# A change to a kernel

A Trainium2 kernel in raw Bass. Each change is traced through the code before it is run; then its result is given, and at the end why.

## The inputs

From the reference program:

~~~python
kernel_name = 'mk_macaron_d1_jaxref_r8_068b1b'
_drawn_inputs = setup_inputs
def setup_inputs(seed: int=0):
    np.random.seed(seed)
    _w = jnp.asarray
    def _L0_attn_setup():
        import jax, jax.numpy as jnp
        import numpy as np
        HEADS = 16
        PHI = (1.0 + np.sqrt(5.0)) / 2.0
        def phi_bias(L):
            pos = jnp.arange(L, dtype=jnp.float32) * PHI % 1.0
            dist = jnp.abs(pos[:, None] - pos[None, :])
            return jnp.log(jnp.exp(-dist) + 1e-08)
        key = jax.random.key(seed)
        k1, k2, k3, k4 = jax.random.split(key, 4)
        B, L, D = (2, 256, 128)
        x = jax.random.normal(k1, (B, L, D), dtype=jnp.float32)
        w_qkv = jax.random.normal(k2, (D, 3 * D), dtype=jnp.float32) * D ** (-0.5)
        w_proj = jax.random.normal(k3, (D, D), dtype=jnp.float32) * D ** (-0.5)
        b_proj = jax.random.normal(k4, (D,), dtype=jnp.float32) * 0.01
        return {'x': x, 'w_qkv': w_qkv, 'w_proj': w_proj, 'b_proj': b_proj}
    _L0_attn_in = _L0_attn_setup()
    def _L0_ffn_setup():
        import jax, jax.numpy as jnp
        import numpy as np
        DIM = 128
        HIDDEN = 512
        E = 8
        B, S = (2, 512)
        key = jax.random.key(seed)
        ks = jax.random.split(key, 8)
        sd = 1.0 / np.sqrt(DIM)
        sh = 1.0 / np.sqrt(HIDDEN)
        return {'x': jax.random.normal(ks[0], (B, S, DIM), dtype=jnp.float32), 'router_w': jax.random.uniform(ks[1], (DIM, E), jnp.float32, -sd, sd), 'router_b': jax.random.uniform(ks[2], (E,), jnp.float32, -sd, sd), 'w1': jax.random.uniform(ks[3], (E, DIM, 2 * HIDDEN), jnp.float32, -sd, sd), 'b1': jax.random.uniform(ks[4], (E, 2 * HIDDEN), jnp.float32, -sd, sd), 'w2': jax.random.uniform(ks[5], (E, HIDDEN, DIM), jnp.float32, -sh, sh), 'b2': jax.random.uniform(ks[6], (E, DIM), jnp.float32, -sh, sh)}
    _L0_ffn_in = _L0_ffn_setup()
    _d = {'L0_attn_x': _L0_attn_in['x'], 'L0_attn_w_qkv': _L0_attn_in['w_qkv'], 'L0_attn_w_proj': _L0_attn_in['w_proj'], 'L0_attn_b_proj': _L0_attn_in['b_proj'], 'L0_ffn_router_w': _L0_ffn_in['router_w'], 'L0_ffn_router_b': _L0_ffn_in['router_b'], 'L0_ffn_w1': _L0_ffn_in['w1'], 'L0_ffn_b1': _L0_ffn_in['b1'], 'L0_ffn_w2': _L0_ffn_in['w2'], 'L0_ffn_b2': _L0_ffn_in['b2']}
    _x0 = _d['L0_attn_x']
    _d['L0_attn_x'] = jax.random.normal(jax.random.fold_in(jax.random.key(seed), 1), (4, 1024, 128), dtype=_x0.dtype)
    del _x0
    return _d
def setup_inputs(seed=0):
    import zlib
    import numpy as np
    out = dict(_drawn_inputs(seed))
    spreads = {}
    factors = {'L0_attn_b_proj': 3.85, 'L0_ffn_b1': 3.219}
    for name, (base, spread) in spreads.items():
        noise = np.random.default_rng([zlib.crc32(name.encode()), seed]).standard_normal(out[name].shape)
        drawn = base * np.exp(spread * noise) if base else spread * noise
        out[name] = jnp.asarray(drawn.astype(out[name].dtype))
    for name, factor in factors.items():
        out[name] = (out[name] * factor).astype(out[name].dtype)
    return out
~~~

## The kernel

This version passes the check below. Parts that the changes do not touch are left out, as marked.

~~~python
from contextlib import ExitStack
import concourse.bass as bass
from concourse import mybir
P = 128
D = 128
B, L = 4, 1024
NTOK = B * L
NT = NTOK // P
HEADS, DH = 16, 8
NHEAD = B * HEADS
E, HID = 8, 512
ET = NT + E - 1
MAGIC = float(3 << 29)
MAGIC2 = float(3 << 30)
MIDDLE = NTOK // 2
CT = 8
CHUNKS = NT // CT
# ... lines 18 to 23 left out
HALF = 512
# ... lines 25 to 47 left out
AX = mybir.AxisListType
# ... lines 49 to 52 left out
C_ID, C_TRI, C_ONE, C_IOTA, C_CARRY, C_TILE = 0, 128, 256, 384, 392, 464
C_DUMP = C_TILE + ET
C_MASK = C_DUMP + 1
C_SLOT = C_MASK + E
C_DIAG = C_SLOT + 2 * ET
C_END = C_DIAG + KT * P
M_OFF, M_COL, M_VAL = 0, OFFS * 2, OFFS * 2 + KCOLS * CT
M_END = M_VAL + NT
class Mem:
# ... lines 62 to 67 left out
    def sem(self, name):
        return self.ctx.enter_context(self.nc.semaphore(name))
def store_rows(eng, d, g, n):
    to = d.stored[g.turn][0:NTOK].rearrange("(p t) r -> p t r", p=P)
    eng.dma_start(to[:, 4 * n:4 * n + 4, :], g.xn[:, 4 * n:4 * n + 4, :]).then_inc(g.s_put, 16)
# ... lines 73 to 76 left out
def store_empty(eng, d, g):
    eng.dma_start(d.stored[g.turn][NTOK:, :], d.padding).then_inc(g.s_put, 16)
def load_rows(pool, d, g, i):
    pool.indirect_dma_start(
        out=g.xs[:, i % XBUF, :], out_offset=None, in_=d.stored[g.turn],
        in_offset=bass.IndirectOffsetOnAxis(ap=g.idx[:, i:i + 1], axis=0)).then_inc(g.s_xs[i % XBUF], 16)
def load_first_rows(pool, d, g):
    pool.wait_ge(g.s_put, 16 * (NT // 4 + 1))
    pool.wait_ge(g.s_idx, 1)
    for i in range(XBUF - 1):
        load_rows(pool, d, g, i)
class Plan:
    def __init__(self, m, tag, counts):
        self.near, self.pad, self.start, self.mine = (m.sb(f"{n}_{tag}", [P, E + 1]) for n in
                                                      ("near", "pad", "start", "mine"))
        self.at = m.sb(f"at_{tag}", [P, 1])
        self.before, self.eidf = m.sb(f"before_{tag}", [P, ET, E]), m.sb(f"eidf_{tag}", [P, ET])
        self.slot = m.sb(f"slot_{tag}", [P, 2, ET], F16)
        self.above, self.none = m.sb(f"above_{tag}", [P, ET]), m.sb(f"none_{tag}", [P, ET])
        self.s_cnt, self.s_slot, self.s_ids = (m.sem(f"s_{n}_{tag}") for n in ("cnt", "slot", "ids"))
        self.counts = counts
class Router:
    def __init__(self, nc, m, tag, g, psL, table):
        def sb(name, shape, dt=F32):
            return m.sb(f"{name}_{tag}", shape, dt)
        self.v, self.g, self.psL = nc.vector, g, psL
        self.logit_, self.eq_, self.row_ = (sb(n, [P, 2, CT, E]) for n in ("logit", "eq", "row"))
        self.hot_, self.upto = sb("hot", [P, 2, E, CT + 1]), sb("upto", [P, 2, E, CT + 1])
        self.hot16_ = sb("hot16", [P, 2, E, CT], F16)
        self.best_, self.pick_, self.rank_, self.near_ = (sb(n, [P, 2, CT]) for n in ("best", "pick", "posr", "near8"))
        self.off_, self.col_ = (sb(n, [P, 2, CT], F16) for n in ("off", "col"))
        self.onek = sb("onek", [P, 2, KCOLS, CT], F16)
        self.named = sb("named", [P, 2, KCOLS, CT], F16)
        self.hot_off = sb("hot_off", [P, 2, CT // 2, OFFS, 2], F16)
        self.hot_col = sb("hot_col", [P, 2, KCOLS, E, CT], F16)
        self.copy = sb("table", [P, OFFS], F16)
        self.table = table
        self.s_hot, self.s_in, self.s_copy = (m.sem(f"s_{n}_{tag}") for n in ("hots", "table", "tcopy"))
        self.iota = g.const[:, C_IOTA:C_IOTA + E].unsqueeze(1).to_broadcast([P, CT, E])
    def logits(self, c):
        s = c % 2
        return self.v.tensor_tensor(self.logit_[:, s],
                                    self.psL[c % len(self.psL)][:, 0:CT * E].rearrange("p (j e) -> p j e", e=E),
                                    self.g.br[:].unsqueeze(1).to_broadcast([P, CT, E]), ALU.add)
    def best(self, c):
        return self.v.tensor_reduce(self.best_[:, c % 2], self.logit_[:, c % 2], AX.X, ALU.max)
    def equal(self, c):
        s = c % 2
        return self.v.tensor_tensor(self.eq_[:, s], self.logit_[:, s],
                                    self.best_[:, s].unsqueeze(2).to_broadcast([P, CT, E]), ALU.is_equal)
    def number(self, c):
        return self.v.tensor_tensor(self.eq_[:, c % 2], self.eq_[:, c % 2], self.iota, ALU.mult)
    def pick(self, c):
        return self.v.tensor_reduce(self.pick_[:, c % 2], self.eq_[:, c % 2], AX.X, ALU.min)
    def hot(self, c):
        s = c % 2
        return self.v.tensor_tensor(self.hot_[:, s, :, 1:CT + 1].rearrange("p e j -> p j e"), self.iota,
                                    self.pick_[:, s].unsqueeze(2).to_broadcast([P, CT, E]), ALU.is_equal)
    def carry(self, c):
        s = c % 2
        if c == 0:
            return self.v.memset(self.hot_[:, s, :, 0], 0.0)
        return self.v.tensor_copy(self.hot_[:, s, :, 0], self.upto[:, 1 - s, :, CT])
    def hot16(self, c):
        s = c % 2
        return self.v.tensor_tensor(self.hot16_[:, s].rearrange("p e j -> p j e"), self.iota,
                                    self.pick_[:, s].unsqueeze(2).to_broadcast([P, CT, E]), ALU.is_equal)
    def scan(self, c):
        s = c % 2
        return self.v.tensor_tensor_scan(
            self.upto[:, s].rearrange("p e j -> p (e j)"), self.g.const[:, C_CARRY:C_CARRY + (CT + 1) * E],
            self.hot_[:, s].rearrange("p e j -> p (e j)"), 0.0, ALU.mult, ALU.add)
    def row(self, c):
        s = c % 2
        return self.v.tensor_tensor(self.row_[:, s], self.hot_[:, s, :, 1:CT + 1].rearrange("p e j -> p j e"),
                                    self.psL[c % len(self.psL)][:, CT * E:2 * CT * E].rearrange("p (j e) -> p j e", e=E), ALU.mult)
    def rank(self, c):
        return self.v.tensor_reduce(self.rank_[:, c % 2], self.row_[:, c % 2], AX.X, ALU.add)
    def near(self, c):
        return self.v.tensor_scalar(self.near_[:, c % 2], self.rank_[:, c % 2], -float(OFFS - 1) / 2, MAGIC2,
                                    ALU.add, ALU.add)
    def split(self, c):
        s = c % 2
        self.v.tensor_scalar(self.col_[:, s], self.near_[:, s], -MAGIC2, None, ALU.add)
        return self.v.scalar_tensor_tensor(out=self.off_[:, s], in0=self.near_[:, s], scalar=-MAGIC2,
                                           in1=self.rank_[:, s], op0=ALU.add, op1=ALU.subtract)
    def one_column(self, c):
        s = c % 2
        return self.v.tensor_tensor(self.onek[:, s],
                                    self.g.marks[:, M_COL:M_COL + KCOLS * CT].rearrange("p (k j) -> p k j", j=CT),
                                    self.col_[:, s].unsqueeze(1).to_broadcast([P, KCOLS, CT]), ALU.is_equal)
    def name(self, c):
        s = c % 2
        value = self.g.marks[:, M_VAL + c * CT:M_VAL + (c + 1) * CT]
        return self.v.tensor_tensor(self.named[:, s], self.onek[:, s],
                                    value.unsqueeze(1).to_broadcast([P, KCOLS, CT]), ALU.mult)
    def mark_rows(self, c, lo=0, hi=CT):
        s = c % 2
        pairs = [P, (hi - lo) // 2, OFFS, 2]
        return self.v.tensor_tensor(self.hot_off[:, s, lo // 2:hi // 2],
                                    self.g.marks[:, M_OFF:M_OFF + OFFS * 2].rearrange("p (o b) -> p o b", b=2)
                                    .unsqueeze(1).to_broadcast(pairs),
                                    self.off_[:, s, lo:hi].rearrange("p (a b) -> p a b", b=2).unsqueeze(2)
                                    .to_broadcast(pairs), ALU.is_equal)
    def mark_columns(self, c, lo=0, hi=CT):
        s = c % 2
        part = [P, KCOLS, E, hi - lo]
        return self.v.tensor_tensor(self.hot_col[:, s, :, :, lo:hi],
                                    self.named[:, s, :, lo:hi].unsqueeze(2).to_broadcast(part),
                                    self.hot16_[:, s, :, lo:hi].unsqueeze(1).to_broadcast(part), ALU.mult)
    def place_last(self, dve, c):
        h = CT // 2
        dve.wait_ge(self.s_in, c - 1)
        self.one_column(c)
        self.mark_rows(c, 0, h)
        dve.drain()
        self.name(c)
        self.mark_rows(c, h, CT)
        dve.drain()
        self.mark_columns(c, 0, h).then_inc(self.s_hot, 1)
        self.mark_columns(c, h, CT).then_inc(self.s_hot, 1)
        dve.drain()
def use_group(nc, pe, r, xT, n):
    s, at = n // 2 % len(r.psL), n % 2 * 4 * E
    for j in range(4):
        last = nc.tensor.matmul(r.psL[s][:, at + j * E:at + (j + 1) * E], xT[:, n % 2, j * D:(j + 1) * D],
                                r.g.wr[:], start=True, stop=True)
    return last
def rank_chunk(nc, pe, r, c):
    s, at = c % 2, CT * E
    out = r.psL[c % len(r.psL)][:, at:at + CT * E].rearrange("p (j e) -> p j e", e=E)
    nc.tensor.matmul(out, r.g.const[:, C_TRI:C_TRI + P],
                     r.hot_[:, s, :, 1:CT + 1].rearrange("p e j -> p j e"), start=True, stop=False)
    return nc.tensor.matmul(out, r.g.const[:, C_ONE:C_ONE + P],
                            r.upto[:, s, :, 0:CT].rearrange("p e j -> p j e"), start=False, stop=True)
def count_tokens(nc, pe, r, p):
    last = nc.tensor.matmul(p.counts[:, 0:E], r.g.const[:, C_ONE:C_ONE + P], r.upto[:, (CHUNKS - 1) % 2, :, CT],
                            start=True, stop=True)
    last.then_inc(p.s_cnt, 1)
def enter_chunk(nc, pe, r, c):
    pe.wait_ge(r.s_hot, c + 1)
    for j in range(CT):
        if c == CHUNKS - 1 and j == CT // 2:
            pe.wait_ge(r.s_hot, c + 2)
        last = nc.tensor.matmul(r.table, r.hot_col[:, c % 2, :, :, j].rearrange("p k e -> p (k e)"),
                                r.hot_off[:, c % 2, j // 2, :, j % 2], start=(c == 0 and j == 0),
                                stop=(c == CHUNKS - 1 and j == CT - 1), skip_group_check=True)
    last.then_inc(r.s_in, 1)
def copy_table(nc, act, r):
    act.wait_ge(r.s_in, CHUNKS)
    nc.scalar.copy(r.copy[:], r.table).then_inc(r.s_copy, 1)
def pick_tokens(nc, pe, p, r, ids):
    pe.wait_ge(r.s_copy, 1)
    pe.wait_ge(p.s_slot, 1)
    for h in range(2):
        last = nc.tensor.matmul(ids, r.copy[:, h * P:(h + 1) * P], p.slot[:, h, :], start=(h == 0), stop=(h == 1))
    last.then_inc(p.s_ids, 1)
def plan_tiles(nc, dve, g, p, ids):
    dve.wait_ge(p.s_cnt, 1)
    nc.vector.tensor_scalar(p.near[:, 0:E], p.counts[:, 0:E], float(P - 1) / 2, MAGIC, ALU.add, ALU.add)
    nc.vector.memset(p.pad[:, 0:1], 0.0)
    dve.drain()
    nc.vector.tensor_scalar(p.pad[:, 1:E + 1], p.near[:, 0:E], -MAGIC, None, ALU.add)
    dve.drain()
    nc.vector.tensor_tensor_scan(p.start[:], g.const[:, C_ONE:C_ONE + E + 1], p.pad[:], 0.0, ALU.mult, ALU.add)
    dve.drain()
    nc.vector.tensor_tensor(p.mine[:, 0:E], p.start[:, 0:E], g.const[:, C_MASK:C_MASK + E], ALU.mult)
    dve.drain()
    nc.vector.tensor_reduce(p.at[:], p.mine[:, 0:E], AX.X, ALU.add)
    dve.drain()
    nc.vector.tensor_scalar(p.slot[:], g.const[:, C_SLOT:C_SLOT + 2 * ET].rearrange("p (h i) -> p h i", i=ET),
                            p.at[:], None, ALU.is_equal).then_inc(p.s_slot, 1)
    nc.vector.tensor_tensor(p.before[:], p.start[:, 1:E + 1].unsqueeze(1).to_broadcast([P, ET, E]),
                            g.const[:, C_TILE:C_TILE + ET].unsqueeze(2).to_broadcast([P, ET, E]), ALU.is_le)
    dve.drain()
    nc.vector.tensor_reduce(p.eidf[:], p.before[:], AX.X, ALU.add)
    dve.drain()
    nc.vector.tensor_scalar(g.eid[:], p.eidf[0:1, :], float(E - 1), None, ALU.min)
    dve.wait_ge(p.s_ids, 1)
    nc.vector.tensor_scalar(p.above[:], ids, 0.0, -1.0, ALU.is_gt, ALU.mult)
    nc.vector.tensor_scalar(p.none[:], ids, 0.0, g.const[:, C_DUMP:C_DUMP + 1], ALU.is_equal, ALU.mult)
    dve.drain()
    nc.vector.scalar_tensor_tensor(out=p.above[:], in0=ids, scalar=float(MIDDLE), in1=p.above[:],
                                   op0=ALU.add, op1=ALU.add)
    dve.drain()
    nc.vector.tensor_tensor(g.idx[:], p.above[:], p.none[:], ALU.add).then_inc(g.s_idx, 1)
    dve.drain()
def ready_first_tile(nc, dve, g):
    dve.wait_ge(g.s_w, 16 * (2 * E + 1))
    e = dve.value_load(g.eid[0:1, 0:1], min_val=0, max_val=E - 1)
    nc.vector.tensor_copy(g.w1s[:, 0, :], g.w1[:, bass.ds(e * W1, W1)])
def halve_bias(nc, act, g):
    act.wait_ge(g.s_w, 16 * (2 * E + 1))
    nc.scalar.mul(g.b2, g.b2, 0.5)
def run_up(nc, pe, g, r):
    for _ in range(RUNUP):
        nc.tensor.matmul(r.table, g.const[:, C_ONE:C_ONE + P], g.const[:, 0:OFFS], start=True, stop=True)
def phase_first(nc, d, g):
    groups = NT // 4
    with ExitStack() as ctx:
        m = Mem(nc, ctx)
        def sem(name):
            return m.sem(f"s_{name}_first")
# ... lines 280 to 283 left out
        stats, mv = sb("stats", [P, CHUNKS, CT, 6]), sb("mv", [P, CHUNKS, CT, 2])
        var, std, rstd, less = (sb(n, [P, CHUNKS, CT]) for n in ("var", "std", "rstd", "less"))
        xT = sb("xT", [P, 2, HALF])
        psT, psL = banks("psT", 2), banks("psL", CHUNKS)
        psI = m.ps("psI_first", [P, HALF])
        s_var, s_std, s_rs, s_xn, s_xa, s_tp, s_xT, s_used = (
            sem(n) for n in ("var", "std", "rs", "xn", "xa", "tp", "xT", "used"))
        s_upto, s_rank, s_small, s_marks, s_again, s_fill = (
            sem(n) for n in ("upto", "rank", "small", "marks", "again", "fill"))
        xq, fill = sb("xq", [P, 4 * EARLY, D]), sb("fill", [P, OFFS])
        xn, xt = g.xn, g.xt
        s_src = {n: sem(f"src{n}") for n in (0, 1, 2, 4, 6)}
        router = Router(nc, m, "first", g, psL, psI[:, 0:OFFS])
        plan = Plan(m, "first", m.ps("psC_first", [P, HALF]))
# ... lines 298 to 300 left out
        def live(c):
            return 0 <= c < CHUNKS
        def load_x(eng, n, count):
            eng.dma_start(xt[:, 4 * n:4 * (n + count), :],
                          d.x[:, n * HALF:(n + count) * HALF].rearrange("p (j d) -> p j d", d=D))\
                .then_inc(s_src[n], 16)
        def load_early(eng, n, count):
            eng.dma_start(xq[:, 4 * n:4 * (n + count), :].rearrange("p j d -> p (j d)"),
# ... lines 309 to 312 left out
        def _(sp):
            load_early(sp, 0, 1)
            load_early(sp, 1, 1)
            sp.dma_start(g.const[:, 0:C_DIAG], d.const[:, 0:C_DIAG]).then_inc(s_small, 16)
            load_early(sp, 2, 2)
            load_x(sp, 4, 2)
            load_x(sp, 6, 2)
            sp.dma_start(g.marks[:], d.marks).then_inc(s_marks, 16)
            sp.dma_start(xt[:, 0:EARLY * 4, :], d.x[:, 0:EARLY * HALF].rearrange("p (j d) -> p j d", d=D))\
                .then_inc(s_again, 16)
            store_empty(sp, d, g)
            for n in range(groups):
                load_first_layer(sp, d, g, n)
                load_second_layer(sp, d, g, n)
                if n == 0:
                    sp.wait_ge(s_again, 16)
                    sp.wait_ge(s_xn, 1)
                else:
                    sp.wait_ge(s_xa, n)
                store_rows(sp, d, g, n)
            sp.dma_start(g.b2, d.b2.partition_broadcast(P)).then_inc(g.s_w, 16)
        @block.gpsimd
        def _(pool):
            nc.gpsimd.memset(fill[:], 0.0).then_inc(s_fill, 1)
            load_first_rows(pool, d, g)
        @block.vector
        def _(dve):
            def statistics(c, lo=0, hi=CT):
                for j in range(lo, hi):
                    nc.vector.bn_stats(stats[:, c, j, :], x_of(CT * c + j))
            def aggregate(c, lo=0, hi=CT):
                for j in range(lo, hi):
                    nc.vector.bn_aggr(mv[:, c, j, :], stats[:, c, j, :])
            def variance(c, lo=0, hi=CT):
                nc.vector.tensor_scalar(var[:, c, lo:hi], mv[:, c, lo:hi, 1], LN_EPS, None, ALU.add)\
                    .then_inc(s_var, 1)
            def inverse(c, count, lo=0, hi=CT):
                dve.wait_ge(s_std, count)
                nc.vector.reciprocal(rstd[:, c, lo:hi], std[:, c, lo:hi])
                dve.drain()
                nc.vector.scalar_tensor_tensor(out=less[:, c, lo:hi], in0=mv[:, c, lo:hi, 0], scalar=-1.0,
                                               in1=rstd[:, c, lo:hi], op0=ALU.mult, op1=ALU.mult).then_inc(s_rs, 1)
            def normalise_first():
                for j in range(4):
                    last = nc.vector.tensor_scalar(xn[:, j, 0:D], x_of(j), mv[:, 0, j, 0:1], rstd[:, 0, j:j + 1],
                                                   ALU.subtract, ALU.mult)
# ... lines 359 to 370 left out
            variance(0, 4, 8)
            normalise_first()
            inverse(0, 2, 4, 8)
            for c in (1, 2):
                dve.wait_ge(s_src[2 * c], 16)
                statistics(c)
                dve.drain()
                aggregate(c)
                dve.drain()
                variance(c)
                if c == 1:
                    inverse(1, 3)
            dve.wait_ge(s_small, 3 * 16)
            for t in range(0, CHUNKS + 1):
                choose, place = live(t), live(t - 1)
                if choose:
                    dve.wait_ge(s_used, 2 * t + 2)
                    router.logits(t)
                if place:
                    dve.wait_ge(s_rank, t)
                    router.row(t - 1)
                dve.drain()
                if choose:
                    router.best(t)
                if place:
                    router.rank(t - 1)
                if t == 0:
                    inverse(2, 4)
                dve.drain()
                if choose:
                    router.equal(t)
                if place:
                    router.near(t - 1)
                if t == 0:
                    dve.wait_ge(s_src[6], 16)
                    statistics(3)
                dve.drain()
                if choose:
                    router.number(t)
                if place:
                    router.split(t - 1)
                if t == 0:
                    aggregate(3)
                dve.drain()
                if choose:
                    router.pick(t)
                if t == CHUNKS:
                    router.place_last(dve, t - 1)
                    break
                if place:
                    if t == 1:
                        dve.wait_ge(s_marks, 16)
                    router.one_column(t - 1)
                if t == 0:
                    variance(3)
                dve.drain()
                if choose:
                    router.hot(t)
                    router.carry(t)
                    router.hot16(t)
                if place:
                    router.name(t - 1)
                dve.drain()
                if choose:
                    router.scan(t).then_inc(s_upto, 1)
                if t == 1:
                    inverse(3, 5)
                if place:
                    if t >= 3:
                        dve.wait_ge(router.s_in, t - 2)
                    router.mark_rows(t - 1)
                    router.mark_columns(t - 1).then_inc(router.s_hot, 1)
                dve.drain()
            plan_tiles(nc, dve, g, plan, ids)
            ready_first_tile(nc, dve, g)
        @block.tensor
        def _(pe):
            def unread(count, bank):
                for _ in range(count):
                    nc.tensor.matmul(bank[:, 0:OFFS], fill[:, 0:P], fill[:], start=True, stop=True)
            pe.wait_ge(s_fill, 1)
            unread(7, plan.counts)
            pe.wait_ge(s_small, 3 * 16)
            def turn(n):
                if n == 0:
                    pe.wait_ge(s_xn, 1)
                else:
                    pe.wait_ge(s_xa, n)
                if n >= 2:
                    pe.wait_ge(s_xT, n - 1)
                for j in range(4):
                    last = nc.tensor.transpose(psT[n % 2][:, j * D:(j + 1) * D], xn[:, 4 * n + j, 0:D], g.ident)
                last.then_inc(s_tp, 1)
                unread(1, plan.counts)
            def use(n):
                pe.wait_ge(s_xT, n + 1)
                use_group(nc, pe, router, xT, n).then_inc(s_used, 1)
                if n < groups - 1:
                    unread(1, plan.counts)
# ... lines 470 to 474 left out
            def rank(c):
                pe.wait_ge(s_upto, c + 1)
                rank_chunk(nc, pe, router, c).then_inc(s_rank, 1)
            logits(0)
            logits(1)
            rank(0)
            logits(2)
            rank(1)
            logits(3)
            rank(2)
# ... lines 485 to 487 left out
            rank(3)
            count_tokens(nc, pe, router, plan)
# ... lines 490 to 494 left out
            pick_tokens(nc, pe, plan, router, ids)
            run_up(nc, pe, g, router)
        @block.scalar
        def _(act):
# ... lines 499 to 512 left out
            def root_of(c, count, lo=0, hi=CT):
                act.wait_ge(s_var, count)
                nc.scalar.activation(std[:, c, lo:hi], var[:, c, lo:hi], ACT.Sqrt).then_inc(s_std, 1)
# ... lines 516 to 522 left out
            for c in range(1, CHUNKS):
# ... lines 524 to 526 left out
                if c + 1 < CHUNKS:
# ... lines 528 to 532 left out
            nc.scalar.activation(warm[:], g.const[0:1, 0:1], ACT.Sigmoid)
def phase_attend(nc, d, g):
    groups = NT // 4
    with ExitStack() as ctx:
# ... lines 537 to 549 left out
        s_src = [m.sem(f"s_src{n}_attend") for n in range(5)]
        s_var, s_std, s_xn, s_tp, s_xT = (m.sem(f"s_{n}_attend") for n in ("var", "std", "xn", "tp", "xT"))
        s_prep, s_qk, s_vp, s_v = (m.sem(f"s_{n}_attend") for n in ("prep", "qk", "vp", "v"))
        s_hi, s_less1, s_mid, s_less2, s_lo = (
            m.sem(f"s_{n}_attend") for n in ("hi", "less1", "mid", "less2", "lo"))
# ... lines 555 to 566 left out
        def _(sp):
# ... lines 568 to 585 left out
        def _(pool):
            for n in range(groups):
                pool.wait_ge(s_xn, n + 1)
                rows = x[:, 4 * n:4 * n + 4, :]
                nc.gpsimd.tensor_tensor(rows, rows, g.bproj[:].unsqueeze(1).to_broadcast([P, 4, D]), ALU.add)
        @block.vector
        def _(dve):
            nc.vector.tensor_scalar(minus[:], g.ident, -1.0, None, ALU.mult).then_inc(s_prep, 1)
            nc.vector.tensor_scalar(g.wqkv[:, 0:D], g.wqkv[:, 0:D], float(DH) ** -0.5, None, ALU.mult)\
                .then_inc(s_prep, 1)
            def maximum(n):
                dve.wait_ge(s_s, n + 1)
                nc.vector.tensor_reduce(g.nmax[0][:, ORDER[n]:ORDER[n] + 1], psM[:], AX.XY, ALU.max,
                                        negate=True).then_inc(s_max, 1)
            for t in range(-2, groups):
                n, s = t + 1, (t + 1) % 2
                if live(n):
                    if n >= 2:
                        dve.wait_ge(s_tp, n - 1)
                    for j in range(4):
                        last = nc.vector.tensor_scalar(
                            xn[:, s, j * D:(j + 1) * D], x[:, 4 * n + j, :],
                            mv[:, s, j, 0:1], rstd[:, s, j:j + 1], ALU.subtract, ALU.mult)
                    last.then_inc(s_xn, 1)
                n, s = t + 2, t % 2
                if live(n):
# ... lines 612 to 618 left out
                    nc.vector.tensor_scalar(var[:, s, :], mv[:, s, :, 1], LN_EPS, None, ALU.add)\
# ... lines 620 to 640 left out
        def _(pe):
# ... lines 642 to 702 left out
        def _(act):
# ... lines 704 to 727 left out
def phase_experts(nc, d, g, tag):
    to = d.results[tag]
    with ExitStack() as ctx:
# ... lines 731 to 742 left out
        S = {n: m.sem(f"s_{n}{tag}") for n in
             ("xt", "xsT", "w1s", "h", "sig", "hid", "xb", "yp", "y")}
        s_st = [m.sem(f"s_st{tag}{s}") for s in range(2)]
        block = ctx.enter_context(nc.Block(no_gpsimd_drain=True))
        T = ET
        def steps(eng, step):
# ... lines 749 to 755 left out
        def _(sp):
            if tag == "a":
                sp.dma_start(g.const[:, C_DIAG:], d.const[:, C_DIAG:]).then_inc(g.s_later, 16)
# ... lines 759 to 763 left out
        def _(pool):
# ... lines 765 to 782 left out
        def _(pe):
# ... lines 784 to 816 left out
        def _(dve):
            def expert(i):
                return dve.value_load(g.eid[0:1, bass.ds(i, 1)], min_val=0, max_val=E - 1)
            def step(i, r, at, q):
                s = r % 2
                if live(at, -1):
                    e = expert(i + 1)
                    dve.wait_ge(s_xs[(r + 1) % XBUF], 16 * (q + (r + 1) // XBUF + 1))
                    nc.vector.tensor_tensor(xb[:, (r + 1) % XBUF, :], g.b2[:, bass.ds(e * D, D)],
                                            xs[:, (r + 1) % XBUF, D:], ALU.add).then_inc(S["xb"], 1)
# ... lines 827 to 832 left out
                if live(at, 1):
# ... lines 834 to 838 left out
                    last = nc.vector.scalar_tensor_tensor(
                        out=y[:, 1 - s, :], in0=psY[1 - s][:, 0:D], scalar=0.5, in1=more,
                        op0=ALU.mult, op1=ALU.add)
                    last.then_inc(S["y"], 1)
                if live(at, 0):
                    if later(at, 0, 2):
                        dve.wait_ge(S["yp"], i - 1)
                    for c in range(4):
# ... lines 847 to 849 left out
                        last = nc.vector.scalar_tensor_tensor(
                            out=hid[:, s, c * P:(c + 1) * P], in0=psA[s][:, c * P:(c + 1) * P],
                            scalar=w1s[:, s, 2 * HID + c:2 * HID + c + 1],
                            in1=sig[:, s, c * P:(c + 1) * P], op0=ALU.add, op1=ALU.mult)
# ... lines 854 to 856 left out
        def _(act):
# ... lines 858 to 884 left out
    lo = (HEADS - 2 + side) * KT
    sp.dma_start(g.den[lo:lo + KT, (B - 1) % 2, :], src).then_inc(g.s_den_in[B - 1], 16)
def load_last_num(eng, g, osum, quarters, landed):
    for c in quarters:
        for side in range(2):
            lo = (HEADS - 2 + side) * DH
            eng.dma_start(g.num[lo:lo + DH, (B - 1) % 2, c * QUART:(c + 1) * QUART],
                          osum[32 * c:32 * c + DH, side * QUART:(side + 1) * QUART]).then_inc(landed, 16)
def load_num(sp, d, g, b, lo=0, hi=HEADS):
    sums = d.sums.rearrange("(b h) e t -> b h e t", h=HEADS)
    sp.dma_start(g.num[lo * DH:hi * DH, b % 2, :], sums[b, lo:hi, 0:DH, :]).then_inc(g.s_num_in[b], 16)
# ... lines 896 to 903 left out
def store_parts(eng, d, g, n, z):
    for slot, parts in (((0, "mhl"), (3, "h")), ((0, "hml"), (3, "hm")))[z]:
# ... lines 906 to 911 left out
        eng.dma_start(to, src).then_inc(g.s_out[n // 2], 16)
def load_max_parts(sp, d, g, head, batch, b):
    at = head * (2 * L) + batch * (BATCHSTEP - DIMSTEP)
# ... lines 915 to 919 left out
    at = head * (2 * L) + batch * (BATCHSTEP - DIMSTEP)
# ... lines 921 to 924 left out
def phase_attention_last(nc, d, g):
    with ExitStack() as ctx:
# ... lines 927 to 939 left out
        s_mr = [m.sem(f"s_mr{n}") for n in range(NBUF)]
        s_one = m.sem("s_one")
        s_s, s_max = g.s_s, g.s_max
        s_mp, s_mt = m.sem("s_mp"), m.sem("s_mt")
        s_t, s_exp = m.sem("s_t"), m.sem("s_exp")
        s_diag, s_vst = m.sem("s_diag"), m.sem("s_vst")
        s_pv, s_ev = m.sem("s_pv"), m.sem("s_ev")
# ... lines 947 to 954 left out
        pickhead = g.const[:, C_DIAG:C_DIAG + KT * P]
        psO, psT = [psS[0][:, n, :] for n in range(2)], psS[1][:, 0, :]
        psL = [psS[1][:, 1, :], psE[2][:]]
        psD = psE[0:2]
        s_aT_last = m.sem("s_aT_late")
        s_pick, s_spread, s_num_late = m.sem("s_pick"), m.sem("s_spread"), m.sem("s_num_late")
        warm = m.sb("warm_last", [1, 1])
        s_aT, s_o, s_x, s_var, s_std, s_rs, s_xn, s_xa, s_tp, s_xT = (
            m.sem(f"s_{n}_last") for n in ("aT", "o", "x", "var", "std", "rs", "xn", "xa", "tp", "xT"))
        s_used, s_upto, s_rank, s_read = (m.sem(f"s_{n}_last") for n in ("used", "upto", "rank", "read"))
        router = Router(nc, m, "last", g, psL, psV[:, 0:OFFS])
        plan = Plan(m, "last", psL[CHUNKS % 2])
# ... lines 967 to 973 left out
        def steps(eng, step, lo, hi):
            for i in range(lo, NBUF):
                step(i, i, i, 0)
            with eng.Fori(0, N // NBUF - 2) as q:
                for k in range(NBUF, 2 * NBUF):
                    step(q * NBUF + k, k, None, q)
            for i in range(N - NBUF, hi):
# ... lines 981 to 991 left out
        def wait_normalised(eng, n):
            if n < 4:
                eng.wait_ge(s_xn, n + 1)
            elif n == 6:
                eng.wait_ge(s_xn, 5)
            else:
                eng.wait_ge(s_xa, {4: 1, 5: 2, 7: 3}[n])
        @block.sync
        def _(sp):
# ... lines 1001 to 1075 left out
        def _(pe):
# ... lines 1077 to 1165 left out
            def rank(c):
                pe.wait_ge(s_upto, c + 1)
                rank_chunk(nc, pe, router, c).then_inc(s_rank, 1)
# ... lines 1169 to 1196 left out
            def unread(count):
                for _ in range(count):
                    nc.tensor.matmul(psD[0][:, 0:OFFS], g.const[:, C_ONE:C_ONE + P], g.const[:, 0:OFFS],
# ... lines 1200 to 1203 left out
            rank(0)
# ... lines 1205 to 1218 left out
            rank(1)
# ... lines 1220 to 1228 left out
            rank(2)
            enter_chunk(nc, pe, router, 1)
            unread(2)
            rank(3)
            count_tokens(nc, pe, router, plan)
# ... lines 1234 to 1237 left out
            pick_tokens(nc, pe, plan, router, ids)
            run_up(nc, pe, g, router)
        @block.vector
        def _(dve):
# ... lines 1242 to 1246 left out
            def step(i, r, at, q):
                for n in range(KT):
# ... lines 1249 to 1259 left out
                    if live(at, 2) and (at != -2 or n >= AHEAD):
# ... lines 1261 to 1264 left out
                        nc.vector.tensor_reduce(nmax[r % 2][:, qt:qt + 1], psS[n % 2][:], AX.XY, ALU.max,
# ... lines 1266 to 1271 left out
            def divide_last(n):
# ... lines 1273 to 1278 left out
                nc.vector.tensor_tensor(aT[:, n % 2, :], g.num[:, (B - 1) % 2, n % 2 * HALF:(n % 2 + 1) * HALF],
                                        psD[n % 2][:], ALU.mult).then_inc(s_aT_last, 1)
            def new_x(n):
                dve.wait_ge(s_o, n + 1)
                nc.vector.tensor_tensor(
                    xt[:, 4 * n:4 * n + 4, :], psO[n % 2].rearrange("p (j d) -> p j d", d=D),
                    xt[:, 4 * n:4 * n + 4, :], ALU.add).then_inc(s_x, 1)
# ... lines 1286 to 1291 left out
            def variance(c):
                return nc.vector.tensor_scalar(var[:, c % 2, :], mv[:, c % 2, :, 1], LN_EPS, None, ALU.add)
            def inverse(c):
# ... lines 1295 to 1298 left out
                nc.vector.scalar_tensor_tensor(out=less[:, s, :], in0=mv[:, s, :, 0], scalar=-1.0,
                                               in1=rstd[:, s, :], op0=ALU.mult, op1=ALU.mult).then_inc(s_rs, 1)
            def normalise(n):
                s = n // 2 % 2
                for j in range(4):
                    k = n % 2 * 4 + j
                    last = nc.vector.tensor_scalar(
                        xn[:, 4 * n + j, 0:D], xt[:, 4 * n + j, :],
                        mv[:, s, k, 0:1], rstd[:, s, k:k + 1], ALU.subtract, ALU.mult)
                last.then_inc(s_xn, 1)
            def inverse_root(s):
                nc.vector.tensor_scalar(bits[:], var[:, s, :].bitcast(I32), 1, None, ALU.logical_shift_right)
                nc.vector.tensor_scalar(half_var[:], var[:, s, :], -0.5, None, ALU.mult)
                dve.drain()
                nc.vector.tensor_scalar(rstd[:, s, :].bitcast(I32), bits[:], -1.0, float(0x5f3759df),
                                        ALU.mult, ALU.add)
                for _ in range(3):
                    dve.drain()
                    nc.vector.tensor_tensor(root[:], rstd[:, s, :], rstd[:, s, :], ALU.mult)
                    dve.drain()
                    nc.vector.tensor_tensor(root[:], root[:], half_var[:], ALU.mult)
                    dve.drain()
                    nc.vector.scalar_tensor_tensor(out=rstd[:, s, :], in0=root[:], scalar=1.5,
                                                   in1=rstd[:, s, :], op0=ALU.add, op1=ALU.mult)
                dve.drain()
            def prepare_early(c):
                for n in (2 * c, 2 * c + 1):
                    new_x(n)
                    dve.drain()
                    statistics(n)
                dve.drain()
                aggregate(c)
                dve.drain()
                variance(c)
                dve.drain()
                inverse_root(c % 2)
                for n in (2 * c, 2 * c + 1):
                    normalise(n)
            def route(choose=None, place=None, fresh=None):
                if choose is not None:
                    dve.wait_ge(s_used, 2 * choose + 2)
                    router.logits(choose)
                if place is not None:
                    dve.wait_ge(s_rank, place + 1)
                    router.row(place).then_inc(s_read, 1)
                if fresh is not None:
                    new_x(2 * fresh)
                dve.drain()
                if choose is not None:
                    router.best(choose)
                if place is not None:
                    router.rank(place)
                if fresh is not None:
                    statistics(2 * fresh)
                dve.drain()
                if choose is not None:
                    router.equal(choose)
                if place is not None:
                    router.near(place)
                if fresh is not None:
                    new_x(2 * fresh + 1)
                dve.drain()
                if choose is not None:
                    router.number(choose)
                if place is not None:
                    router.split(place)
                if fresh is not None:
                    statistics(2 * fresh + 1)
                dve.drain()
                if place == CHUNKS - 1:
                    router.place_last(dve, place)
                    return
                if choose is not None:
                    router.pick(choose)
                if place is not None:
                    router.one_column(place)
                if fresh is not None:
                    aggregate(fresh)
                dve.drain()
                if choose is not None:
                    router.hot(choose)
                    router.carry(choose)
                    router.hot16(choose)
                if place is not None:
                    router.name(place)
                if fresh is not None:
                    variance(fresh).then_inc(s_var, 1)
                dve.drain()
                if choose is not None:
                    router.scan(choose).then_inc(s_upto, 1)
                if place is not None:
                    if place >= 2:
                        dve.wait_ge(router.s_in, place - 1)
                    router.mark_rows(place)
                    router.mark_columns(place).then_inc(router.s_hot, 1)
                dve.drain()
            steps(dve, step, -2, N - 1)
            prepare_early(0)
            prepare_early(1)
            route(choose=0)
            new_x(4)
            dve.drain()
            statistics(4)
            new_x(5)
            reciprocals(B - 1)
            dve.drain()
            statistics(5)
            dve.drain()
            aggregate(2)
            dve.drain()
            variance(2).then_inc(s_var, 1)
            divide_last(6)
            divide_last(7)
            inverse(2)
            route(choose=1, place=0, fresh=3)
            inverse(3)
            normalise(6)
            route(choose=2, place=1)
            route(choose=3, place=2)
            route(place=3)
            plan_tiles(nc, dve, g, plan, ids)
            ready_first_tile(nc, dve, g)
        @block.scalar
        def _(act):
# ... lines 1423 to 1449 left out
            def between(at, p):
# ... lines 1451 to 1454 left out
                if (at, p) == (N, 3):
                    nc.scalar.activation(warm[:], g.const[0:1, 0:1], ACT.Sqrt)
# ... lines 1457 to 1470 left out
            nc.scalar.activation(warm[:], g.const[0:1, 0:1], ACT.Exp)
# ... lines 1472 to 1485 left out
            nc.scalar.activation(warm[:], g.const[0:1, 0:1], ACT.Sigmoid)
        @block.gpsimd
        def _(pool):
# ... lines 1489 to 1491 left out
            diag = g.const[:, C_DIAG:C_DIAG + KT * P].rearrange("p (k q) -> p k q", q=P)
            def step(i, r, at, q):
                if live(at, 1):
# ... lines 1495 to 1500 left out
                    nc.gpsimd.tensor_tensor(mp[:, 0, :], nm[:], none[:], ALU.add)
                    pool.drain()
                    nc.gpsimd.tensor_tensor(mp[:, 1, :], nm[:], mp[:, 0, :], ALU.subtract).then_inc(s_mp, 1)
                if live(at, 0):
# ... lines 1505 to 1509 left out
                    for h in range(2):
                        pool.wait_ge(s_exp, 16 * i + 8 * (h + 1))
                        dst = diag_blocks(prob[r % 2], h)
                        nc.gpsimd.tensor_tensor(dst, dst, diag[:, 4 * h:4 * h + 4, :],
                                                ALU.mult).then_inc(s_diag, 1)
# ... lines 1515 to 1521 left out
                    divide(2)
                if (at, h) == (N - 2, 0):
                    divide(3)
                if (at, h) == (N - 2, 1):
                    divide(4)
                if (at, h) == (N - 1, 0):
                    divide(5)
            def diag_blocks(pr, h):
                full = pr[:, 0:P]
                return bass.AP(tensor=full.tensor, offset=full.offset + 4 * h * (PBLK + P),
                               ap=[list(full.ap[0]), [PBLK + P, 4], [1, P]])
            def divide(n):
                b, c = n // 2, slice(n % 2 * HALF, (n % 2 + 1) * HALF)
                if n % 2 == 0:
                    pool.wait_ge(g.s_num_in[b], 16)
                    pool.wait_ge(g.s_each[b], 16)
                if n >= 2:
                    pool.wait_ge(s_o, n - 1)
                nc.gpsimd.tensor_tensor(aT[:, n % 2, :], g.num[:, b % 2, c], g.each[:, b % 2, c], ALU.mult)\
                    .then_inc(s_aT, 1)
            steps(pool, step, -1, 64)
            pool.wait_ge(s_ev, N // 2)
            load_last_num(pool, g, osum[(N // 2 - 1) % 2], (2, 3), s_num_late)
            load_first_rows(pool, d, g)
class Names:
    pass
def build(nc, ins, out):
    d, g = Names(), Names()
    d.x, d.w_qkv, d.w_proj, d.b_proj, d.router_w, d.router_b = ins[0:6]
    d.w1, d.w2, d.b2, d.const, d.padding, d.pickhead, d.qbias, d.kbias, d.marks = ins[6:15]
    d.stored = {turn: nc.dram_tensor(f"stored_{turn}", (NTOK + EMPTY, ROW), F32,
                                     kind="Internal").ap() for turn in "ab"}
    d.y = nc.dram_tensor("results", (NTOK, D), F32, kind="Internal").ap()
    d.results = {"a": d.y, "b": out}
    d.sums = nc.dram_tensor("weighted_sums", (NHEAD, 32, L), F32, kind="Internal").ap()
    d.rec = nc.dram_tensor("reciprocals", (B, HEADS, L), F32, kind="Internal").ap()
    d.qk = nc.dram_tensor("qk_parts", (B, SLOTS, DH, HEADS, 2, L), BF16, kind="Internal").ap()
    with ExitStack() as ctx:
        m = Mem(nc, ctx)
        g.rows = m.sb("rows", [P, NT * ROW])
        g.xn = g.rows[:].rearrange("p (t r) -> p t r", r=ROW)
        g.xt = g.xn[:, :, D:]
        g.const = m.sb("const", [P, C_END])
        g.ident = g.const[:, C_ID:C_ID + P]
        g.wr = m.sb("wr", [P, E])
        g.br = m.sb("br", [P, E])
# ... lines 1568 to 1570 left out
        g.s_later, g.s_go = m.sem("s_later"), m.sem("s_go")
# ... lines 1572 to 1575 left out
        def experts(tag):
            g.s_w, g.s_put, g.s_idx = (m.sem(f"s_{n}{tag}") for n in ("w", "put", "idx"))
            g.s_xs = [m.sem(f"s_xs{tag}{n}") for n in range(XBUF)]
# ... lines 1579 to 1588 left out
        with ExitStack() as actx:
# ... lines 1590 to 1592 left out
            g.s_num_in, g.s_den_in, g.s_rec_out, g.s_each = (
                [am.sem(f"s_{n}{b}") for b in range(B)] for n in ("num_in", "den_in", "rec_out", "each"))
            g.s_rec = am.sem("s_rec")
            g.s_os = [am.sem(f"s_os{s}") for s in range(2)]
# ... lines 1597 to 1600 left out
            g.s_mop = [am.sem(f"s_mop{n}") for n in range(NBUF)]
            g.s_op = [am.sem(f"s_op{n}") for n in range(NBUF)]
            g.s_init = am.sem("s_init")
            g.s_out = [am.sem(f"s_out{b}") for b in range(B)]
            g.nmax = [am.sb(f"nmax{s}", [P, KT]) for s in range(2)]
            g.s_s, g.s_max = am.sem("s_s"), am.sem("s_max")
# ... lines 1607 to 1613 left out
def kernel(L0_attn_x, L0_attn_w_qkv, L0_attn_w_proj, L0_attn_b_proj, L0_ffn_router_w, L0_ffn_router_b,
# ... lines 1615 to 1624 left out
    def parts(a):
        hi = a.astype(bf16)
        mid = (a - hi.astype(np.float32)).astype(bf16)
        lo = (a - hi.astype(np.float32) - mid.astype(np.float32)).astype(bf16)
        return hi, mid, lo
# ... lines 1630 to 1640 left out
    const = np.zeros((P, C_END), np.float32)
    const[:, C_ID:C_ID + P] = np.eye(P)
    const[:, C_TRI:C_TRI + P] = np.triu(np.ones((P, P)), 1)
    const[:, C_ONE:C_ONE + P] = 1.0
# ... lines 1645 to 1649 left out
    for t in range(KT):
        pt = p[t * P:(t + 1) * P].astype(np.float64)
        const[:, C_DIAG + t * P:C_DIAG + (t + 1) * P] = np.exp(-2.0 * np.maximum(0.0, pt[None, :] - pt[:, None]))
    const[:, C_IOTA:C_IOTA + E] = np.arange(E) - E
    const[:, C_CARRY:C_CARRY + (CT + 1) * E] = np.tile([0.0] + [1.0] * CT, E)
    const[:, C_TILE:C_TILE + ET] = np.arange(ET) * P
    const[:, C_DUMP] = NTOK + np.arange(P) - MIDDLE
    const[:, C_MASK:C_MASK + E] = (np.arange(P) % E)[:, None] == np.arange(E)
    for h in range(2):
        const[:, C_SLOT + h * ET:C_SLOT + (h + 1) * ET] = \
# ... lines 1660 to 1670 left out
    arrays = {
# ... lines 1672 to 1681 left out
        "const": const, "padding": padding, "pickhead": pickhead.reshape(P, KT * P),
# ... lines 1683 to 1696 left out
~~~

## The check

Each version is built for the chip and then run in the instruction-level simulator with its race detector on. The run must end, and the outputs must be finite and agree with the reference within bounds. A version can fail by a data race, a semaphore race, a deadlock, NaN or inf, wrong values, a read of memory that it has not written, or a refusal by the build. The simulator fills memory that was never written with NaN and refuses most reads of bytes that still belong to an earlier tile. The race detector takes semaphore waits and drains, with what follows from them, as order. Queue order serves between TensorE's matmuls and transposes, except in the row-tile case below; on another engine it does not order a compute instruction's write after an earlier compute instruction's read, whatever the distance. It also counts as data races, when nothing orders them, two engines on one PSUM bank and 32-partition quadrant, reads included; two matmuls from different row tiles of one tiling mode into one bank and quadrant; and two Pool instructions in which different Q7 cores both read or both write the same 16 partitions, the cores being counted from each operand's start partition. A wait on an engine's compute instruction covers its earlier compute instructions. Most reads of SBUF or PSUM bytes last written under another tensor's name are refused, padding included.

## Change 1, to the kernel above

~~~diff
--- before.py
+++ after.py
@@ -99,7 +99,7 @@
     def __init__(self, nc, m, tag, g, psL, table):
         def sb(name, shape, dt=F32):
             return m.sb(f"{name}_{tag}", shape, dt)
-        self.v, self.g, self.psL = nc.vector, g, psL
+        self.v, self.pool, self.g, self.psL = nc.vector, nc.gpsimd, g, psL
         self.logit_, self.eq_, self.row_ = (sb(n, [P, 2, CT, E]) for n in ("logit", "eq", "row"))
         self.hot_, self.upto = sb("hot", [P, 2, E, CT + 1]), sb("upto", [P, 2, E, CT + 1])
         self.hot16_ = sb("hot16", [P, 2, E, CT], F16)
@@ -111,7 +111,8 @@
         self.hot_col = sb("hot_col", [P, 2, KCOLS, E, CT], F16)
         self.copy = sb("table", [P, OFFS], F16)
         self.table = table
-        self.s_hot, self.s_in, self.s_copy = (m.sem(f"s_{n}_{tag}") for n in ("hots", "table", "tcopy"))
+        self.s_hot, self.s_in, self.s_copy, self.s_off, self.s_rows = (
+            m.sem(f"s_{n}_{tag}") for n in ("hots", "table", "tcopy", "offs", "marked"))
         self.iota = g.const[:, C_IOTA:C_IOTA + E].unsqueeze(1).to_broadcast([P, CT, E])
     def logits(self, c):
         s = c % 2
@@ -158,8 +159,17 @@
     def split(self, c):
         s = c % 2
         self.v.tensor_scalar(self.col_[:, s], self.near_[:, s], -MAGIC2, None, ALU.add)
+        if c >= 2:
+            self.v.wait_ge(self.s_rows, c - 1)
         return self.v.scalar_tensor_tensor(out=self.off_[:, s], in0=self.near_[:, s], scalar=-MAGIC2,
-                                           in1=self.rank_[:, s], op0=ALU.add, op1=ALU.subtract)
+                                           in1=self.rank_[:, s], op0=ALU.add, op1=ALU.subtract)\
+            .then_inc(self.s_off, 1)
+    def pool_marks(self):
+        for c in range(CHUNKS - 1):
+            self.pool.wait_ge(self.s_off, c + 1)
+            if c >= 2:
+                self.pool.wait_ge(self.s_in, c - 1)
+            self.mark_rows(c, 0, CT, self.pool).then_inc(self.s_rows, 1)
     def one_column(self, c):
         s = c % 2
         return self.v.tensor_tensor(self.onek[:, s],
@@ -170,10 +180,10 @@
         value = self.g.marks[:, M_VAL + c * CT:M_VAL + (c + 1) * CT]
         return self.v.tensor_tensor(self.named[:, s], self.onek[:, s],
                                     value.unsqueeze(1).to_broadcast([P, KCOLS, CT]), ALU.mult)
-    def mark_rows(self, c, lo=0, hi=CT):
+    def mark_rows(self, c, lo=0, hi=CT, eng=None):
         s = c % 2
         pairs = [P, (hi - lo) // 2, OFFS, 2]
-        return self.v.tensor_tensor(self.hot_off[:, s, lo // 2:hi // 2],
+        return (eng or self.v).tensor_tensor(self.hot_off[:, s, lo // 2:hi // 2],
                                     self.g.marks[:, M_OFF:M_OFF + OFFS * 2].rearrange("p (o b) -> p o b", b=2)
                                     .unsqueeze(1).to_broadcast(pairs),
                                     self.off_[:, s, lo:hi].rearrange("p (a b) -> p a b", b=2).unsqueeze(2)
@@ -215,6 +225,8 @@
     last.then_inc(p.s_cnt, 1)
 def enter_chunk(nc, pe, r, c):
     pe.wait_ge(r.s_hot, c + 1)
+    if c < CHUNKS - 1:
+        pe.wait_ge(r.s_rows, c + 1)
     for j in range(CT):
         if c == CHUNKS - 1 and j == CT // 2:
             pe.wait_ge(r.s_hot, c + 2)
@@ -334,6 +346,7 @@
         @block.gpsimd
         def _(pool):
             nc.gpsimd.memset(fill[:], 0.0).then_inc(s_fill, 1)
+            router.pool_marks()
             load_first_rows(pool, d, g)
         @block.vector
         def _(dve):
@@ -438,7 +451,6 @@
                 if place:
                     if t >= 3:
                         dve.wait_ge(router.s_in, t - 2)
-                    router.mark_rows(t - 1)
                     router.mark_columns(t - 1).then_inc(router.s_hot, 1)
                 dve.drain()
             plan_tiles(nc, dve, g, plan, ids)
@@ -1389,7 +1401,6 @@
                 if place is not None:
                     if place >= 2:
                         dve.wait_ge(router.s_in, place - 1)
-                    router.mark_rows(place)
                     router.mark_columns(place).then_inc(router.s_hot, 1)
                 dve.drain()
             steps(dve, step, -2, N - 1)
@@ -1542,6 +1553,7 @@
             steps(pool, step, -1, 64)
             pool.wait_ge(s_ev, N // 2)
             load_last_num(pool, g, osum[(N // 2 - 1) % 2], (2, 3), s_num_late)
+            router.pool_marks()
             load_first_rows(pool, d, g)
 class Names:
     pass
~~~

### Trace

1. Hunks in order.
   - `Router.__init__` adds `self.pool` and two semaphores per router, `s_off` and `s_rows`.
   - `split(c)` gains a Vector wait `s_rows >= c-1` for c >= 2 and an increment of `s_off`. It writes `off_[:, c%2]`.
   - `pool_marks` is new. For c = 0, 1, 2 Pool waits for `s_off >= c+1`, and for `s_in >= c-1` at c = 2, then writes `hot_off[:, c%2]` and increments `s_rows`.
   - `mark_rows` takes an engine argument.
   - `enter_chunk(c)` adds a PE wait `s_rows >= c+1` for c < 3.
   - In phase_first, Pool calls `pool_marks` after the memset of `fill`, and Vector drops `mark_rows(t - 1)`.
   - In phase_attention_last, `route` drops `mark_rows(place)`, and Pool calls `pool_marks` before `load_first_rows`.

2. Constants. NT = 32 and CT = 8, so CHUNKS = 4 and `pool_marks` covers chunks 0, 1 and 2. Chunk 3 stays on Vector in `place_last`. `s_off` is raised 4 times per router, once by each split, and Pool waits for 1, 2, 3. `s_rows` is raised 3 times, PE waits for 1, 2, 3, and Vector waits for 1 and 2. The counts fit, and each semaphore has one incrementing engine.

3. Can Pool read `off_` before Vector writes it, or Vector overwrite it too early? `split(c)` puts `.then_inc(self.s_off, 1)` on the writer of `off_`, and Pool waits for c+1. The overwrite of slot 0 is split(2), behind `s_rows >= 1`, so Pool's read for chunk 0 is finished. Split(3) waits for `s_rows >= 2`, so the read for chunk 1 is finished. Both directions hold.

4. Is `hot_off` protected against PE?
   - Pool c = 0 and 1 are first writes of slots 0 and 1.
   - Pool c = 2 rewrites slot 0 after `s_in >= 1`, which means enter_chunk(0) is complete.
   - `place_last(3)` on Vector rewrites slot 1. It waits for `s_in >= 2`, and split(3) has already waited for `s_rows >= 2`, so both PE's reads and Pool's write of slot 1 are past.
   - PE reads of chunks 0 to 2 wait for `s_rows >= c+1`. Chunk 3 is ordered by `s_hot`, which follows `place_last`.

   These accesses are all ordered.

5. Deadlock by hand. Pool chunk 0 needs split(0). PE enter_chunk(0) needs `s_hot` 1 and `s_rows` 1. Split(2) needs `s_rows` 1, which depends only on split(0). Split(3) needs `s_rows` 2, which depends only on split(1). Pool chunk 2 needs split(2) and enter_chunk(0). No edge points back. In the last phase Pool reaches `pool_marks` after its steps and `wait_ge(s_ev, N // 2)`, and the same Pool queue issued `divide(5)` earlier. Some PE lines there are left out, but the printed waits form no cycle.

6. Operand legality. `hot_off`, `marks` and `off_` are all SBUF operands, so the rule that Pool cannot touch PSUM is kept. All start at partition 0 over 128 partitions, so each Q7 core uses its own 16 partitions in every instruction. The comparison is elementwise with at most four dimensions. The Trainium skill does not list is_equal for Pool specifically.

7. The third operand of the moved instruction is `self.g.marks[:, M_OFF:M_OFF + OFFS * 2]`. Who writes it, and what does Pool wait on? In phase_first SP issues `sp.dma_start(g.marks[:], d.marks).then_inc(s_marks, 16)`. The only printed consumer wait is on Vector at t == 1: `if t == 1: dve.wait_ge(s_marks, 16)`, placed just before `router.one_column(t - 1)`.

8. Vector's order at t = 1:
   - logits(1), row(0), drain
   - best(1), rank(0), drain
   - equal(1), near(0), drain
   - number(1), split(0), which raises `s_off` to 1, drain
   - pick(1)
   - `wait_ge(s_marks, 16)`
   - one_column(0)

   The `s_off` increment therefore comes before the marks wait. Formerly `mark_rows(0)` ran on Vector well after that wait. Now Pool runs `mark_rows(0)` after `s_off >= 1` alone, and that increment carries no knowledge of `s_marks`.

9. Could another chain supply the order?
   - Pool's earlier queue holds only the memset of `fill`.
   - Split(0) follows Vector's waits on `s_small`, `s_src[6]`, `s_used`, `s_rank` and `s_std`. `s_small` is raised by the constants' and other small loads. `s_src[6]` belongs to `load_x(sp, 6, 2)`, issued before marks on SP.
   - SP itself waits for `s_again`, the DMA issued after marks. The Trainium skill's DMA page states that completion is not FIFO per issuing engine and that only the full 16 means all data landed. `s_src[6]` does not cover the marks load, and before Pool's chunk 0 read neither Vector nor Pool waits for `s_again`.
   - Lines 359 to 370 and parts of 470 to 494 and 499 to 532 are left out. A wait on `s_marks` there would make the explicit one at t == 1 redundant, and the printed lines show none.

   Pool's chunk 0 read and the DMA write of `g.marks` are unordered.

10. Pool chunk 1 waits for split(1) at t = 2, which follows Vector's marks wait at t = 1, so that read is ordered, and so is chunk 2. In the last phase `g.marks` was loaded in the first phase and its DMA was waited for there. Only chunk 0 of phase_first is exposed.

11. How would it show? The marks DMA is issued early, before the reload of `xt`, and split(0) comes after full statistics and one ranked chunk. The bytes have probably landed when Pool reads them, which would give right values. The detector judges by waits, though, and finds none between the DMA write and the Pool read. A late DMA would instead give unwritten bytes, which is the less likely form.

12. Forecast: the double-buffer handshakes on `off_` and `hot_off` close and no cycle appears. The moved instruction left its `s_marks` wait behind on Vector, after the increment that releases Pool. A data race on `g.marks` between its load and Pool's first `mark_rows` should be reported, whatever the timing.

Verdict before the run: it fails with a data race (chance of passing: 5 in 100).

### Result

The version was refused by the build.

~~~text
AssertionError: tensor_tensor on nc.gpsimd: is_equal with in0 dt.float16, in1 dt.float16 and out dt.float16 has no Pool-engine datapath: with a floating-point out the Pool engine runs only pow, or add, subtract and mult on floating-point inputs (neuron-cc: NCC_IBIR766 "the Pool engine only supports pow/add/subtract/mult for float TensorTensor", or NCC_IXCG966 / NCC_IXCG083 when in0 is a 32- or 64-bit integer); use nc.vector.tensor_tensor
  line 346, in phase_first: @block.gpsimd
  line 349, in _: router.pool_marks()
  line 172, in pool_marks: self.mark_rows(c, 0, CT, self.pool).then_inc(self.s_rows, 1)
  line 186, in mark_rows: return (eng or self.v).tensor_tensor(self.hot_off[:, s, lo // 2:hi // 2],
~~~

## Trying a fix

The build refuses the Pool tensor_tensor that `self.mark_rows(c, 0, CT, self.pool)` issues: all three operands are fp16, the operation is is_equal, and for a floating-point output Pool allows only pow, add, subtract or mult there. The change moved the engine and kept Vector's operation. A repair must build the same one-hot without comparing two tensors on Pool. A subtract of `off_` from the offsets, then a tensor_scalar test for 0.0, keeps the work on Pool; handing the test to Vector would return part of it. The second instruction reads what the first writes, so a drain stands between. The one `pool_marks` serves both phases. The refusal also hides what steps 7 to 9 found: Pool's first read of `g.marks` needs its own `s_marks` wait.

~~~diff
--- before.py
+++ after.py
@@ -170,5 +170,8 @@
             if c >= 2:
                 self.pool.wait_ge(self.s_in, c - 1)
-            self.mark_rows(c, 0, CT, self.pool).then_inc(self.s_rows, 1)
+            self.mark_rows(c, 0, CT, self.pool)
+            self.pool.drain()
+            self.pool.tensor_scalar(self.hot_off[:, c % 2], self.hot_off[:, c % 2], 0.0, None,
+                                    ALU.is_equal).then_inc(self.s_rows, 1)
     def one_column(self, c):
         s = c % 2
@@ -188,5 +191,5 @@
                                     .unsqueeze(1).to_broadcast(pairs),
                                     self.off_[:, s, lo:hi].rearrange("p (a b) -> p a b", b=2).unsqueeze(2)
-                                    .to_broadcast(pairs), ALU.is_equal)
+                                    .to_broadcast(pairs), ALU.subtract if eng else ALU.is_equal)
     def mark_columns(self, c, lo=0, hi=CT):
         s = c % 2
@@ -347,4 +350,5 @@
         def _(pool):
             nc.gpsimd.memset(fill[:], 0.0).then_inc(s_fill, 1)
+            pool.wait_ge(s_marks, 16)
             router.pool_marks()
             load_first_rows(pool, d, g)
~~~

Subtract is on the message's list, and the small whole-number offsets likely give exact fp16 differences, zero only on a match. `s_rows` now rises on the second instruction and covers the first. The later rewrite of slot 0 follows `s_in`, which PE raises after `s_rows`. The marks wait closes the hidden race and adds no cycle. The main risk is that Pool refuses is_equal in tensor_scalar too; left-out semaphore totals are a smaller one. Chance of passing: 76 in 100.

The patched version stopped with an error in the simulator.

~~~text
RuntimeError: Attempt to update semaphore #135 s_stb1 in software dma but it must start at 0 and instead its value is 1
~~~

### A second try, on top of the first

The first refusal is gone: the build took subtract and tensor_scalar on Pool, so another fault now shows. Semaphore #135, `s_stb1`, holds 1 where Pool's first DMA increment of it must find 0. It is the second `s_st` semaphore of phase_experts with tag b. The change added `s_off` and `s_rows` to each of two Routers, four semaphores in all; likely their shift of the numbering gave `s_stb1` one that an earlier phase left at 1. The allocator is not printed. A repair must supply the order without new semaphores. Pool can wait on `s_hot`, raised by Vector after `split(c)`. Its own three increments can go on `s_copy`, before ScalarE's copy, which follows `s_in` 4; `pick_tokens` then waits for 4. This also drops the fourth `s_off` increment, which nothing awaited.

~~~diff
--- before.py
+++ after.py
@@ -112,6 +112,5 @@
         self.copy = sb("table", [P, OFFS], F16)
         self.table = table
-        self.s_hot, self.s_in, self.s_copy, self.s_off, self.s_rows = (
-            m.sem(f"s_{n}_{tag}") for n in ("hots", "table", "tcopy", "offs", "marked"))
+        self.s_hot, self.s_in, self.s_copy = (m.sem(f"s_{n}_{tag}") for n in ("hots", "table", "tcopy"))
         self.iota = g.const[:, C_IOTA:C_IOTA + E].unsqueeze(1).to_broadcast([P, CT, E])
     def logits(self, c):
@@ -161,11 +160,10 @@
         self.v.tensor_scalar(self.col_[:, s], self.near_[:, s], -MAGIC2, None, ALU.add)
         if c >= 2:
-            self.v.wait_ge(self.s_rows, c - 1)
+            self.v.wait_ge(self.s_copy, c - 1)
         return self.v.scalar_tensor_tensor(out=self.off_[:, s], in0=self.near_[:, s], scalar=-MAGIC2,
-                                           in1=self.rank_[:, s], op0=ALU.add, op1=ALU.subtract)\
-            .then_inc(self.s_off, 1)
+                                           in1=self.rank_[:, s], op0=ALU.add, op1=ALU.subtract)
     def pool_marks(self):
         for c in range(CHUNKS - 1):
-            self.pool.wait_ge(self.s_off, c + 1)
+            self.pool.wait_ge(self.s_hot, c + 1)
             if c >= 2:
                 self.pool.wait_ge(self.s_in, c - 1)
@@ -173,5 +171,5 @@
             self.pool.drain()
             self.pool.tensor_scalar(self.hot_off[:, c % 2], self.hot_off[:, c % 2], 0.0, None,
-                                    ALU.is_equal).then_inc(self.s_rows, 1)
+                                    ALU.is_equal).then_inc(self.s_copy, 1)
     def one_column(self, c):
         s = c % 2
@@ -230,5 +228,5 @@
     pe.wait_ge(r.s_hot, c + 1)
     if c < CHUNKS - 1:
-        pe.wait_ge(r.s_rows, c + 1)
+        pe.wait_ge(r.s_copy, c + 1)
     for j in range(CT):
         if c == CHUNKS - 1 and j == CT // 2:
@@ -242,5 +240,5 @@
     nc.scalar.copy(r.copy[:], r.table).then_inc(r.s_copy, 1)
 def pick_tokens(nc, pe, p, r, ids):
-    pe.wait_ge(r.s_copy, 1)
+    pe.wait_ge(r.s_copy, CHUNKS)
     pe.wait_ge(p.s_slot, 1)
     for h in range(2):
~~~

The printed allocations return to those of the passing kernel, so `s_stb1` should again start at 0. `s_copy` counts three Pool increments, then ScalarE's, which comes after `s_in` 4 and so after PE's wait for three. Pool waits only for `s_hot` counts that PE also awaits, and no cycle appears. The risks are a left-out reader of `s_copy` and a stale value with a cause other than the numbering. Chance of passing: 83 in 100.

The patched version passed the check.

The pass confirms that the set of edits cures the refusal and clears the semaphore error; the patched version was not run on a chip. That four added semaphores shifted the numbering stays a guess at left-out allocation. So the runs do not show that a repair must do without new semaphores, as the second try put it. Waiting on `s_hot` gives up Pool's overlap with Vector's work between `split(c)` and `mark_columns(c)`, and makes Pool's added `s_marks` wait redundant. No run tested that wait alone.

## Why change 1 failed

The rule that decides the refusal comes from the message: on Pool a `tensor_tensor` with a floating-point output has a short list of operations, and a comparison is not on it. Before the change `self.v` issued this one on Vector.

A second rule showed in the simulator: a semaphore that a software DMA raises has to be 0 at its first use by a DMA. The Trainium skill's page "DMA: Bandwidth & Descriptors" states this too. The first patched version broke it in the last experts phase; what left the value there was not isolated.

On a chip. The build refuses this version, so no program exists and nothing reaches a chip.

The trace in hindsight. Step 6 went wrong. It asked whether the operands suit Pool, settled memory space, partitions and dimensions, and then moved on. Legality of the operation itself was left open.

The printed code gave a clue: the Pool `tensor_tensor` calls that are printed use only `ALU.add`, `ALU.subtract` and `ALU.mult`, while every `ALU.is_equal` printed in the kernel before the change is on Vector. `off_` and `hot_off` are declared F16, so the operation is a floating-point comparison.

Steps 7 to 9 found a second fault, the read of `g.marks`. The printed lines support it as a likely race, but no run showed it: the build stopped first, and both tries carried a wait on `s_marks`. Step 12 ranked the race first although a build refusal precedes any run. Step 11's guess about when the bytes land was also not run.

Step 2 checked the counts of `s_off` and `s_rows` and found that they fit. It did not ask what the new semaphores, or the `s_off` increment that nobody awaits, leave for later phases. The first try's run stopped on a semaphore that did not start at 0. The patched version has neither new semaphore and passes.

To carry over. When an instruction moves from Vector to Pool, check its ALU operation together with its dtypes, as well as memory and partitions: with a floating-point output the builder takes a `tensor_tensor` there only for pow, or for add, subtract and mult on floating-point inputs. The list is for that instruction: it took `is_equal` in a Pool `tensor_scalar`. Check too that waits left on the old engine, such as that on `s_marks`, still precede the moved read. A later software DMA needs its semaphore to start at 0, so check what added semaphores and increments leave behind. Carrying the handoff on existing ones such as `s_hot` and `s_copy` passed here, though the runs do not show that adding any is wrong.
